# A change to a kernel

A Trainium2 kernel in raw Bass. Each change is traced through the code before it is run; then its result is given, and at the end why.

## The inputs

From the reference program:

~~~python
kernel_name = 'mk_prb_d1_jaxref_r4_2d5e0e'
~~~

The reference program's inputs, by name, type and shape:

~~~text
L0_attn_x: float32 [2, 2048, 512]
L0_attn_Wq: float32 [16, 32, 32]
L0_attn_Wdkv: float32 [16, 128, 32]
L0_attn_Wuk: float32 [16, 128, 32]
L0_attn_Wuv: float32 [16, 128, 32]
L0_attn_ln_g: float32 [16, 128]
L0_attn_ln_b: float32 [16, 128]
L0_attn_Wo_h: float32 [16, 32, 32]
L0_attn_Wo: float32 [512, 512]
L0_attn_bo: float32 [512]
L0_ffn_gate_w: float32 [512, 8]
L0_ffn_gate_b: float32 [8]
L0_ffn_expert_w: float32 [8, 512, 512]
L0_ffn_expert_b: float32 [8, 512]
~~~

## The kernel

This version passes the check below. Parts that the changes do not touch are left out, as marked.

~~~python
import numpy as np
import concourse.bass as bass
from concourse import mybir
from contextlib import ExitStack
def layer_kernel(nc, x, Wq, Wdkv, Wuk, Wuv, ln_g, ln_b, Wo_h, Wo, bo,
                 gate_w, gate_b, expert_w, expert_b, out):
    f32, f16, u32, i32 = mybir.dt.float32, mybir.dt.float16, mybir.dt.uint32, mybir.dt.int32
    ALU, ACT, AX = mybir.AluOpType, mybir.ActivationFunctionType, mybir.AxisListType.X
    ds = bass.ds
    B, S, E = x.shape
    H, L, HD = Wdkv.shape
    NE = gate_w.shape[1]
    P = 128
    KB = E // P
    HK = P // HD
    CH = 512
    CT = CH // P
    NC = S // CH
    ST = S // P
    BH = B * H
    V1 = HD + 1
    SCALE = 1.0 / float(L) ** 0.5
    WS = 256.0
    TOP = 2
    NT = B * ST
    PT = -(-(NT * TOP + NE - 1) // 2) * 2
    MS = 64.0
    AHEAD_G = 4
    LOWEST = -3.0e38
    FAR = 32768.0
    EPS = 1e-5
    q_dram = nc.dram_tensor("q_pieces", (2, BH * HD, S), f16, kind="Internal").ap()
    k_dram = nc.dram_tensor("k_pieces", (2, BH * HD, S), f16, kind="Internal").ap()
    v_dram = nc.dram_tensor("v_rows", (BH, P, ST, V1), f32, kind="Internal").ap()
    xn_dram = nc.dram_tensor("xn_rows", (NT * P, 2 * E), f16, kind="Internal").ap()
    id_dram = nc.dram_tensor("token_of_place", (P * PT, 1), u32, kind="Internal").ap()
    y_dram = nc.dram_tensor("expert_rows", (PT * P, E), f32, kind="Internal").ap()
    ctx = ExitStack()
    with ctx:
        def sb(name, shape, dt):
            return ctx.enter_context(nc.sbuf_tensor(name, shape, dt))
        def sem(name):
            return ctx.enter_context(nc.semaphore(name))
# ... lines 44 to 50 left out
        bv_bc = sb("bv_bc", [P, E], f32)
        ident = sb("ident", [P, P], f32)
        ident16 = sb("ident16", [P, P], f16)
        tri = sb("tri", [P, P], f32)
# ... lines 55 to 58 left out
        eps = sb("eps", [P, 1], f32)
        ws_col = sb("ws_col", [P, 1], f32)
        deny = sb("deny", [P, P], f16)
        later = sb("later", [P, 2, 2 * P], f16)
        iota = sb("iota", [P, PT], f32)
        chosen = sb("chosen", [P, TOP, NT, NE], f16)
        place = sb("place", [P, TOP, NT], u32)
        place_at = sb("place_at", [P, TOP, NT], u32)
# ... lines 67 to 69 left out
        token_id = sb("token_id", [P, NT], u32)
        cur = sb("cur", [P, 2 * TOP], u32)
        cur_id = sb("cur_id", [P, AHEAD_G], u32)
        ids = sb("ids", [P, PT], u32)
        x_g0 = sb("x_g0", [P, 2 * E], f16)
        def carve(arena):
            at = [0]
            def take(n, dt=f32):
                w = n if dt == f32 else n // 2
                a = arena[:, at[0]:at[0] + w]
                at[0] += w
                assert at[0] <= arena.shape[1], at[0]
                return a if dt == f32 else a.bitcast(dt)
            return take
# ... lines 84 to 126 left out
        probs = [tB(2 * CH) for _ in range(4)]
        q_st = [tB(S, f16) for _ in range(2)]
        k_st = [tB(S, f16) for _ in range(2)]
        v_sb = [tB(ST * V1).rearrange("p (j f) -> p j f", j=ST) for _ in range(2)]
        ot = [tB(CH) for _ in range(2)]
        PMS = 6
        pm = sb("pm", [P, NC, CT, PMS], f32)
        mx = sb("mx", [P, NC, CT], f32)
        mx16 = sb("mx16", [P, NC, CT], f16)
        half_b = sb("half_b", [P, CT, V1], f32)
# ... lines 137 to 154 left out
        acc = [tD(E) for _ in range(B)]
        y_g = [[tD(E) for _ in range(TOP)] for _ in range(B)]
        x_g = [x_g0[:, :]] + [y_g[q // 2][q % 2].bitcast(f16) for q in range(1, AHEAD_G)]
        junk = bv_bc[:, :].rearrange("p (r c) -> p r c", r=CT)
        PS = ctx.enter_context(nc.psum_tensor("PS", [P, 8, CH], f32))
        s = {n: sem(n) for n in (
            "eb_done w_in wqo_in g_in wo_in gate_in bias_in boc_done bob_ps bob_done zeroed consts wc_ps wc_done gw_done fold_ps fold_done bk_ps bk_done bv_ps bv_done "
            "wot_ps wot_done comb_ps comb_hi comb_done gates_done dve0 "
            "bd_done x_in0 x_in1 stage_in0 stage_in1 stage_free pool_link mv_done sd4_done xn_done xh_done xl_done tp_ps "
            "xt_done y_ps q_ps g_ps prod_done var_done sd_done rs_done xr_done tr2_ps xrt_done qh_done ql_done "
            "k_ps kh_done kl_done vv_ps v_done lg_done dve_rows dve_gates x_out0 x_out1 q_out0 q_out1 k_out0 k_out1 v_out0 v_out1 "
            "ld0 ld1 b_zero s1_ps s1_done mx_done m_ps m_done s2_ps exp_done pv_done ot_done tr_ps norm_done dveB "
            "counted cnt_ps cnt_done placed dveR id_zero id_done ids_in "
            "cur_done xg_in0 xg_in1 xg_in2 xg_in3 gt_ps gT_done z_ps half_done y_done y_st0 y_st1 "
            "xc_in0 xc_in1 o_hi_done o_lo_done otp_ps oT_done proj_ps yg_in0 yg_in1 gather_at acc_done out_done0 out_done1 dveE dve_z"
        ).split()}
        def linker(engine, semaphore, base=0):
            n = [0]
            def link(ins):
                n[0] += 1
                ins.then_inc(semaphore, 1)
                engine.wait_ge(semaphore, count(base + n[0]))
            return link, n
        START = 4
        FROM_ZERO = ("id_zero", "id_done", "ids_in", "xg_in0", "xg_in1", "xg_in2", "xg_in3",
                     "yg_in0", "yg_in1")
        def count(n):
            return n + START
        def start(engine, part):
            for semaphore in [s[name] for name in s if name not in FROM_ZERO][part::5]:
                engine.sem_inc(semaphore, START)
        def wait_stored(engine):
            for h in range(2):
                engine.wait_ge(s[f"q_out{h}"], count(16 * 2 * B * NC))
                engine.wait_ge(s[f"k_out{h}"], count(16 * 2 * B * NC))
                engine.wait_ge(s[f"x_out{h}"], count(16 * B * NC))
                engine.wait_ge(s[f"v_out{h}"], count(16 * NC))
# ... lines 192 to 200 left out
        PER_IT = B * CT
        def ahead_tile(i, p, o, more):
            q = p + o
            if q < 0 or (q >= PER_IT and not more):
                return None
            ii = i + q // PER_IT
            q %= PER_IT
            return ii * PER_IT + q, q // CT, q % CT, ii
        def run_tiles(engine, step):
            for p in range(-ROWS_AHEAD, 0):
                step(0, p, True)
            with engine.Fori(0, NC - 1) as i:
                for p in range(PER_IT):
                    step(i, p, True)
            for p in range(PER_IT):
                step(NC - 1, p, False)
        QUERIES_AHEAD, TURN_AHEAD, ROWS_AHEAD = 2, 3, 4
# ... lines 218 to 229 left out
        UNITS = head_units()
        NU = len(UNITS)
        LAST = {max(k for k, un in enumerate(UNITS) if un[0] == c): c for c in range(NC)}
        FIRST = {min(k for k, un in enumerate(UNITS) if un[0] == c): c for c in range(NC)}
        PIECES = [(i, p, min(CH, P * (i + 1) - CH * p)) for i in range(ST) for p in range(i // CT + 1)]
        NP_ = len(PIECES)
        PV_LAG = 2
        S1_FROM = 5
        LEAD = range(PV_LAG + 1)
        SPAN = range(PV_LAG + 1, 2 * NU + PV_LAG + 1)
        EARLY = NP_ - 2 * S1_FROM
        def slot_pieces(k):
            if k < S1_FROM:
                return [(0, EARLY + 2 * k), (0, EARLY + 2 * k + 1)]
            return [(1, 2 * (k - S1_FROM)), (1, 2 * (k - S1_FROM) + 1)]
        CHUNK_END = {max(n for n, pc in enumerate(PIECES) if pc[0] // CT == c): c for c in range(NC)}
        def slot_max_rows(k):
            done = slot_pieces(k - 1) if k else []
            return [(ahead, CHUNK_END[n]) for ahead, n in done if n in CHUNK_END]
        assert 2 * (NU - S1_FROM) == EARLY and (NP_ - 1) // 2 * 2 + 1 == NP_ - 1
        def free_bank(kk):
            return 7 - UNITS[(kk - PV_LAG) % NU][0] % 2
        @block.sync
        def _(sp):
            start(sp, 0)
# ... lines 255 to 264 left out
            def step(i, p, more):
                at = ahead_tile(i, p, 1, more)
                if at:
                    n, u, tl, ii = at
                    sp.wait_ge(s["stage_free"], count(n - 1))
                    sp.dma_start(stage[tl % 2], ew_v[:, ds(ii * B + u, 1), tl, :].rearrange("p e o -> p (e o)")
                                 ).then_inc(s[f"stage_in{tl % 2}"], 16)
                at = ahead_tile(i, p, ROWS_AHEAD - 1, more)
                if at and at[2] == CT - 1 and more:
                    n, u, tl, ii = at
                    sp.wait_ge(s["xn_done"], count(n + 1))
                    sp.dma_start(x_in[u], x_v[u][:, ds((ii + 1) * CT, CT), :]).then_inc(s[f"x_in{u}"], 16)
                at = ahead_tile(i, p, 0, more)
                if at and at[2] % 2:
                    n, u, tl, ii = at
                    h = tl // 2
                    sp.wait_ge(s["kl_done"], count(n + 1))
                    for z, a in enumerate((k_hi, k_lo)):
                        sp.dma_start(k_v[z][u][:, :, ds(ii * CH + h * 2 * P, 2 * P)],
                                     a[:, :, h * 2 * P:(h + 1) * 2 * P]).then_inc(s[f"k_out{h}"], 16)
                    if tl == CT - 1:
                        sp.wait_ge(s["v_done"], count(n + 1))
                        sp.dma_start(v_v[u][:, :, ds(ii * (CT * V1), CT * V1)],
                                     v_st[u].rearrange("p h t f -> p h (t f)")).then_inc(s[f"v_out{u}"], 16)
                at = ahead_tile(i, p, ROWS_AHEAD, more)
                if at and at[2] % 2:
                    n, u, tl, ii = at
                    h = tl // 2
                    sp.wait_ge(s["xl_done"], count(n + 1))
                    sp.dma_start(xn_v[u][:, ds(ii * CT + h * 2, 2), :],
                                 x16[:, h * 2:h * 2 + 2].rearrange("p t z c -> p t (z c)")).then_inc(s[f"x_out{h}"], 16)
                at = ahead_tile(i, p, QUERIES_AHEAD, more)
                if at and at[2] % 2:
                    n, u, tl, ii = at
                    h = tl // 2
                    sp.wait_ge(s["ql_done"], count(n + 1))
                    for z, a in enumerate((q_hi, q_lo)):
                        sp.dma_start(q_v[z][u][:, :, ds(ii * CH + h * 2 * P, 2 * P)],
                                     a[:, :, h * 2 * P:(h + 1) * 2 * P]).then_inc(s[f"q_out{h}"], 16)
            run_tiles(sp, step)
            wait_stored(sp)
            def load_head(bh, u):
                for st, dram, order in ((q_st[u], q_dram, (0, 0, 1)), (k_st[u], k_dram, (0, 1, 0))):
                    for g, z in enumerate(order):
                        sp.dma_start(st[HD * g:HD * (g + 1), :], dram[z][ds(bh * HD, HD), :]).then_inc(s[f"ld{u}"], 16)
                sp.dma_start(v_sb[u], v_dram[ds(bh, 1), :, :, :].rearrange("o r j f -> (o r) j f")).then_inc(s[f"ld{u}"], 16)
            sp.wait_ge(s["stage_free"], count(NT))
            load_head(0, 0)
            load_head(1, 1)
            with sp.Fori(0, BH // 2 - 1) as it:
                for u in range(2):
                    sp.wait_ge(s["pv_done"], count(NU * (it * 2 + u + 1)))
                    load_head(it * 2 + u + 2, u)
            with sp.Fori(0, PT // 2) as i:
                for u in range(2):
                    sp.wait_ge(s["y_done"], count(i * 2 + u + 1))
                    sp.dma_start(y_dram[ds((i * 2 + u) * P, P), :], y_sb[u]).then_inc(s[f"y_st{u}"], 16)
            def residual(i, u):
                sp.dma_start(xc[u], xc_v[u][ds(i, 1), :, :].rearrange("t p d -> (t p) d")).then_inc(s[f"xc_in{u}"], 16)
            def result(i, u):
                sp.wait_ge(s["acc_done"], count(i * B + u + 1))
                sp.dma_start(out_v[u][ds(i, 1), :, :].rearrange("t p d -> (t p) d"), acc[u]).then_inc(s[f"out_done{u}"], 16)
            for u in range(B):
                residual(0, u)
# ... lines 329 to 337 left out
        def _(pool):
# ... lines 339 to 365 left out
            g.affine_select(out=deny[:], in_=deny[:], compare_op=ALU.not_equal, fill=FAR, base=0,
                            pattern=[[-1, P]], channel_multiplier=1)
            g.affine_select(out=later[:], in_=later[:], compare_op=ALU.is_ge, fill=-FAR, base=0,
                            pattern=[[-P, 2], [1, 2 * P]], channel_multiplier=-1).then_inc(s["consts"], 1)
            base = _n[0]
            def step(i, p, more):
                at = ahead_tile(i, p, 0, more)
                if at:
                    n, u, tl, ii = at
                    lnk, cnt = linker(pool, s["pool_link"], n + base)
                    w = stage[tl % 2]
                    pool.wait_ge(s[f"stage_in{tl % 2}"], count((ii * (PER_IT // 2) + u * (CT // 2) + tl // 2 + 1) * 16))
                    hi = w_hi[:, ds(ii * B + u, 1), tl * E:(tl + 1) * E].rearrange("p e c -> p (e c)")
                    lo = w_lo[:, ds(ii * B + u, 1), tl * E:(tl + 1) * E].rearrange("p e c -> p (e c)")
                    g.tensor_tensor(hi, w, ws_col[:].to_broadcast([P, E]), ALU.mult)
                    lnk(g.tensor_tensor(w, w, ws_col[:].to_broadcast([P, E]), ALU.mult))
                    g.tensor_tensor(lo, w, hi, ALU.subtract).then_inc(s["stage_free"], 1)
                    assert cnt[0] == 1
                at = ahead_tile(i, p, QUERIES_AHEAD, more)
                if at:
                    n, u, tl, ii = at
                    pool.wait_ge(s["rs_done"], count(n + 1))
                    pool.wait_ge(s["tr2_ps"], count(n - 1))
                    g.tensor_tensor(xr[tl % 2].rearrange("p (h d) -> p h d", h=H), xn[:, tl, :].rearrange("p (h d) -> p h d", h=H),
                                    rs[tl % 2][:].unsqueeze(2).to_broadcast([P, H, HD]), ALU.mult).then_inc(s["xr_done"], 1)
            assert CT == KB
            run_tiles(pool, step)
            pool.dma_start(id_dram.rearrange("(p t) o -> p (t o)", p=P), zero_ids[:]).then_inc(s["id_zero"], 16)
            pool.wait_ge(s["id_zero"], 16)
            pool.wait_ge(s["placed"], count(1))
            with pool.Fori(0, NT) as i:
                g.tensor_copy(cur[:, 0:TOP], place_at[:, :, ds(i, 1)].rearrange("p k o -> p (k o)"))
                g.tensor_copy(cur_id[:, 0:1], token_id[:, ds(i, 1)])
                g.drain()
                for k in range(TOP):
                    g.indirect_dma_start(out=id_dram, out_offset=bass.IndirectOffsetOnAxis(ap=cur[:, k:k + 1], axis=0),
                                         in_=cur_id[:, 0:1], in_offset=None).then_inc(s["id_done"], 16)
                pool.wait_ge(s["id_done"], (i + 1) * (16 * TOP))
            pool.wait_ge(s["id_done"], 16 * TOP * NT)
            pool.dma_start(ids[:], id_dram.rearrange("(p t) o -> p (t o)", p=P)).then_inc(s["ids_in"], 16)
            pool.wait_ge(s["ids_in"], 16)
            def gathers(i, first):
                for q in range(AHEAD_G):
                    n = i * AHEAD_G + q
                    if first and q == 1:
                        pool.wait_ge(s["norm_done"], count(NC * BH))
                    pool.wait_ge(s["gt_ps"], count(n - AHEAD_G + 1))
                    g.tensor_copy(cur_id[:, q:q + 1], ids[:, ds(n, 1)]).then_inc(s["cur_done"], 1)
                    pool.wait_ge(s["cur_done"], count(n + 1))
                    pool.sem_inc(s["gather_at"], 1)
                    g.indirect_dma_start(out=x_g[q], out_offset=None, in_=xn_dram,
                                         in_offset=bass.IndirectOffsetOnAxis(ap=cur_id[:, q:q + 1], axis=0)
                                         ).then_inc(s[f"xg_in{q}"], 16)
# ... lines 419 to 436 left out
        def _(act):
# ... lines 438 to 456 left out
            def spread(chunk):
                act.wait_ge(s["mv_done"], count(chunk + 1))
                a.activation(sd4[:], mv[:, :, 1], ACT.Sqrt, bias=eps[:]).then_inc(s["sd4_done"], 1)
            def step(i, p, more):
# ... lines 461 to 501 left out
                if at:
                    n, u, tl, ii = at
                    act.wait_ge(s["var_done"], count(n + 1))
                    act.wait_ge(s["rs_done"], count(n - 1))
                    a.activation(sd[tl % 2][:], var[tl % 2][:], ACT.Sqrt, bias=eps[:], scale=1.0 / WS).then_inc(s["sd_done"], 1)
                at = ahead_tile(i, p, ROWS_AHEAD + 1, more)
                if at and at[2] == 0:
                    spread(at[3] * B + at[1])
            spread(0)
            run_tiles(act, step)
            def max_row(sh, w, c, bank):
                act.wait_ge(s["m_ps"], count(sh * NC + c + 1))
                a.activation(q_st[w][3 * HD:3 * HD + 1, c * CH:(c + 1) * CH], PS[3 * HD:3 * HD + 1, bank, :],
                             ACT.Copy).then_inc(s["m_done"], 1)
            def heads(it, more, span):
                for kk in span:
                    if kk < 2 * NU or more:
                        c, j, (wa, wb), off, _m = UNITS[kk % NU]
                        act.wait_ge(s["s2_ps"], count(it * (2 * NU) + kk + 1))
                        act.wait_ge(s["pv_done"], count(it * (2 * NU) + kk - 3))
                        z = PS[:, 2 + 2 * (kk % 2):4 + 2 * (kk % 2), :].rearrange("p a s -> p (a s)")
                        a.activation(probs[kk % 4][:, 0:off + wb], z[:, 0:off + wb], ACT.Exp,
                                     scale=SCALE).then_inc(s["exp_done"], 1)
                        u, k = divmod(kk, NU)
                        for ahead, cc in slot_max_rows(k):
                            if u + ahead < 2 or more:
                                max_row(it * 2 + u + ahead, (u + ahead) % 2, cc, free_bank(kk))
                    pk = kk - PV_LAG
                    if 0 <= pk < 2 * NU and pk % NU in LAST:
                        q = (pk // NU) * NC + LAST[pk % NU]
                        act.wait_ge(s["pv_done"], count(it * (2 * NU) + pk + 1))
                        act.wait_ge(s["tr_ps"], count(it * (2 * NC) + q - 1))
                        a.activation(ot[q % 2][0:2 * HD + V1, :], PS[0:2 * HD + V1, 6 + q % 2, :], ACT.Copy).then_inc(s["ot_done"], 1)
            for c in range(NC - 1):
                max_row(0, 0, c, 7)
            heads(0, True, LEAD)
            with act.Fori(0, BH // 2 - 1) as it:
                heads(it, True, SPAN)
            heads(BH // 2 - 1, False, SPAN)
            def turned(n, u):
                act.wait_ge(s["gt_ps"], count(n + 1))
                act.wait_ge(s["z_ps"], count(n - 1))
                a.activation(xg_T[u].rearrange("p z k c -> p (z k c)"),
                             PS[:, 4 + 2 * u:6 + 2 * u, :].rearrange("p z c -> p (z c)"), ACT.Copy).then_inc(s["gT_done"], 1)
            with act.Fori(0, PT // 2) as i:
                for u in range(2):
                    turned(i * 2 + u, u)
            def first_piece(i, u):
                n = i * B + u
                act.wait_ge(s["otp_ps"], count(n - 1))
                a.activation(o16[u][:, 0].rearrange("p (h d) -> p h d", h=H),
                             attn[:, ds(i, 1), u * H:(u + 1) * H, :].rearrange("p t h d -> p (t h) d"),
                             ACT.Copy).then_inc(s["o_hi_done"], 1)
            def turned_heads(n, u):
                act.wait_ge(s["otp_ps"], count(n + 1))
                act.wait_ge(s["proj_ps"], count(n - 1))
                a.activation(oT[u].rearrange("p z k c -> p (z k c)"),
                             PS[:, 4 + 2 * u:6 + 2 * u, :].rearrange("p z c -> p (z c)"), ACT.Copy).then_inc(s["oT_done"], 1)
# ... lines 560 to 568 left out
        def _(dve):
# ... lines 570 to 585 left out
            def per_head(t):
                return t.rearrange("p (h d) -> p h d", h=H)
# ... lines 588 to 629 left out
            def step(i, p, more):
# ... lines 631 to 676 left out
                if at and at[2] == CT - 1:
                    lnk, cnt = linker(dve, s["dve_gates"], (ii * B + u) * 2)
                    dve.wait_ge(s["g_ps"], count(n + 1))
                    G = PS[:, 7, 0:CT * 2 * NE].rearrange("p (t z e) -> p t z e", t=CT, z=2)
# ... lines 681 to 738 left out
            for e in range(NE):
                lnk(v.scalar_tensor_tensor(out=r_exp, in0=iota[:], scalar=r_cum[:, e:e + 1], in1=r_exp,
                                           op0=ALU.is_ge, op1=ALU.add))
            v.tensor_scalar(expert_of[:], r_exp, float(NE - 1), None, ALU.min).then_inc(s["placed"], 1)
            dve.wait_ge(s["stage_free"], count(NT))
            wait_stored(dve)
            for w in range(2):
                v.memset(k_st[w][3 * HD:3 * HD + 1, :].bitcast(f32), float(np.full(2, -MS, np.float16).view(np.float32)[0]))
            v.memset(pm[:], LOWEST)
            v.memset(PS[:, 6:8, :], 0.0).then_inc(s["b_zero"], 1)
            dve.wait_ge(s["b_zero"], count(1))
            def piece(sh, n):
                i, p, w = PIECES[n]
                c, r = divmod(i, CT)
                seq = sh * NP_ + n
                dve.wait_ge(s["s1_ps"], count(seq + 1))
                bank = n % 2
                if p < i // CT:
                    ins = v.reduce_max(pm[:, c, r, p:p + 1], PS[:, bank, 0:w], AX)
                else:
                    v.reduce_max(pm[:, c, r, p:p + 1], PS[:, bank, 0:w - P + 1], AX)
                    ins = v.tensor_tensor_reduce(out=junk[:, r, :], in0=PS[:, bank, w - P:w], in1=tri[:], scale=1.0,
                                                 scalar=LOWEST, op0=ALU.add, op1=ALU.max,
                                                 accum_out=pm[:, c, r, PMS - 1:PMS])
                ins.then_inc(s["s1_done"], 1)
                if n in CHUNK_END:
                    dve.wait_ge(s["s1_done"], count(seq + 1))
                    v.reduce_max(mx[:, c, :], pm[:, c, :, :], AX).then_inc(s["mx_done"], 1)
                    dve.wait_ge(s["mx_done"], count((sh * NC + c) * 2 + 1))
                    v.tensor_scalar(mx16[:, c, :], mx[:, c, :], 1.0 / MS, None, ALU.mult).then_inc(s["mx_done"], 1)
            def norm(it, q):
                lnk, cnt = linker(dve, s["dveB"], (it * (2 * NC) + q) * 3)
                dve.wait_ge(s["tr_ps"], count(it * (2 * NC) + q + 1))
                T = PS[:, 6 + q % 2, 0:CT * (2 * HD + V1)].rearrange("p (t f) -> p t f", t=CT)
                dve.wait_ge(s["norm_done"], count(it * (2 * NC) + q))
                lnk(v.tensor_copy(half_b[:], T[:, :, 2 * HD:2 * HD + V1]))
                lnk(v.tensor_tensor(whole[:], T[:, :, 0:V1], half_b[:], ALU.add))
                lnk(v.reciprocal(rden[:], whole[:, :, HD:V1]))
                u, c = divmod(q, NC)
                v.tensor_tensor(attn[:, CT * c:CT * (c + 1), ds(it * 2 + u, 1), :].rearrange("p t o d -> p t (o d)"),
                                whole[:, :, 0:HD], rden[:].to_broadcast([P, CT, HD]), ALU.mult).then_inc(s["norm_done"], 1)
            def heads(it, more, span):
                for kk in span:
                    u, k = divmod(kk, NU)
                    if kk < 2 * NU or more:
                        for ahead, n in slot_pieces(k):
                            if u + ahead < 2 or more:
                                piece(it * 2 + u + ahead, n)
                    pk = kk - PV_LAG - 1
                    if pk >= 0 and pk % NU in LAST:
                        norm(it, (pk // NU) * NC + LAST[pk % NU])
            for n in range(EARLY):
                piece(0, n)
            heads(0, True, LEAD)
# ... lines 793 to 808 left out
            def second_piece(i, u):
                n = i * B + u
                dve.wait_ge(s["o_hi_done"], count(n + 1))
                v.tensor_tensor(o16[u][:, 1].rearrange("p (h d) -> p h d", h=H),
                                attn[:, ds(i, 1), u * H:(u + 1) * H, :].rearrange("p t h d -> p (t h) d"),
                                o16[u][:, 0].rearrange("p (h d) -> p h d", h=H), ALU.subtract).then_inc(s["o_lo_done"], 1)
# ... lines 815 to 833 left out
        def _(pe):
# ... lines 835 to 929 left out
            t.matmul(PS[:, 7, 0:NT * NE], upper[:], r_m16, start=True, stop=True)
            t.matmul(PS[:, 7, NT * NE:2 * NT * NE], ones16, r_m16, start=True, stop=True).then_inc(s["cnt_ps"], 1)
            pe.wait_ge(s["cnt_done"], count(1))
            pe.wait_ge(s["b_zero"], count(1))
            def piece(sh, w, n, first):
                i, p, wd = PIECES[n]
                if not (first and n < 2):
                    pe.wait_ge(s["s1_done"], count(sh * NP_ + n - 1))
                t.matmul(PS[:, n % 2, 0:wd], q_st[w][0:3 * HD, i * P:(i + 1) * P], k_st[w][0:3 * HD, p * CH:p * CH + wd],
                         start=True, stop=True).then_inc(s["s1_ps"], 1)
            def max_row(sh, w, c, normed, bank, copied):
                pe.wait_ge(s["mx_done"], count((sh * NC + c + 1) * 2))
                pe.wait_ge(s["ot_done"], count(copied))
                pe.wait_ge(s["norm_done"], count(normed))
                pe.wait_ge(s["m_done"], count(sh * NC + c))
                for r in range(CT):
                    last = t.matmul(PS[3 * HD:3 * HD + 1, bank, r * P:(r + 1) * P], mx16[:, c, r:r + 1], ident16[:],
                                    start=True, stop=True)
                last.then_inc(s["m_ps"], 1)
            def heads(it, more, span):
                made = 0
                rows = 0
                for kk in span:
                    u, k = divmod(kk, NU)
                    if kk < 2 * NU or more:
                        c, j, wds, off, diag = UNITS[k]
                        pe.wait_ge(s["exp_done"], count(it * (2 * NU) + kk - 1))
                        if k in FIRST:
                            pe.wait_ge(s["m_done"], count((it * 2 + u) * NC + c + 1))
                        z = PS[:, 2 + 2 * (kk % 2):4 + 2 * (kk % 2), :].rearrange("p a s -> p (a s)")
                        beside = [(ahead, n) for ahead, n in slot_pieces(k) if u + ahead < 2 or more]
                        if k == S1_FROM and beside:
                            pe.wait_ge(s[f"ld{1 - u}"], count((it + 1 + u) * LOADS))
                        for a in range(2):
                            at = a * off
                            last = t.matmul(z[:, at:at + wds[a]], k_st[u % 2][0:3 * HD + 1, (j + a) * P:(j + a + 1) * P],
                                            q_st[u % 2][0:3 * HD + 1, (c + 1) * CH - wds[a]:(c + 1) * CH],
                                            start=True, stop=not diag)
                            if diag:
                                wm = 2 * P if (c, j, a) == (0, 0, 1) else P
                                last = t.matmul(z[:, at:at + wm], deny[:], later[:, int(wm > P), 0:wm], start=False, stop=True)
                            if a == 0 and beside:
                                ahead, n = beside[0]
                                piece(it * 2 + u + ahead, (u + ahead) % 2, n, False)
                        last.then_inc(s["s2_ps"], 1)
                    else:
                        beside = []
                    pk = kk - PV_LAG
                    piece_first = 0 <= pk and (pk < 2 * NU or more) and pk % NU in FIRST
                    if beside and piece_first:
                        ahead, n = beside[1]
                        piece(it * 2 + u + ahead, (u + ahead) % 2, n, False)
                    if 0 <= pk and (pk < 2 * NU or more):
                        pu, p_ = divmod(pk, NU)
                        c, j, wds, off, _m = UNITS[p_]
                        pe.wait_ge(s["exp_done"], count(it * (2 * NU) + pk + 1))
                        if p_ in FIRST:
                            pe.wait_ge(s["norm_done"], count(it * (2 * NC) + pu * NC + c - 1))
                            pe.wait_ge(s["m_done"], count(it * (2 * NC) + NC - 1 + rows))
                        for a in range(2):
                            rows_ = slice(2 * HD * a, 2 * HD * a + V1)
                            last = t.matmul(PS[rows_, 6 + c % 2, CH - wds[a]:CH], v_sb[pu % 2][:, j + a, :],
                                            probs[pk % 4][:, a * off:a * off + wds[a]],
                                            start=p_ in FIRST, stop=p_ in LAST)
                        last.then_inc(s["pv_done"], 1)
                    if beside and not piece_first:
                        ahead, n = beside[1]
                        piece(it * 2 + u + ahead, (u + ahead) % 2, n, False)
                    if kk < 2 * NU or more:
                        for ahead, cc in slot_max_rows(k):
                            if u + ahead < 2 or more:
                                max_row(it * 2 + u + ahead, (u + ahead) % 2, cc, it * (2 * NC) + made, free_bank(kk),
                                        it * (2 * NC) + (pk // NU) * NC + UNITS[pk % NU][0])
                                rows += 1
                    tk = kk - PV_LAG - 1
                    if tk >= 0 and tk % NU in LAST:
                        q = (tk // NU) * NC + LAST[tk % NU]
                        pe.wait_ge(s["ot_done"], count(it * (2 * NC) + q + 1))
                        pe.wait_ge(s["m_done"], count(it * (2 * NC) + NC - 1 + rows))
                        for r in range(CT):
                            W_ = 2 * HD + V1
                            last = t.transpose(PS[:, 6 + q % 2, r * W_:(r + 1) * W_], ot[q % 2][0:W_, r * P:(r + 1) * P], ident[0:W_, 0:W_])
                        last.then_inc(s["tr_ps"], 1)
                        made += 1
            LOADS = 7 * 16
            pe.wait_ge(s["ld0"], count(LOADS))
            for n in range(EARLY):
                piece(0, 0, n, True)
                if n in CHUNK_END:
                    max_row(0, 0, CHUNK_END[n], 0, 7, 0)
            heads(0, True, LEAD)
            with pe.Fori(0, BH // 2 - 1) as it:
                heads(it, True, SPAN)
            heads(BH // 2 - 1, False, SPAN)
            pe.wait_ge(s["norm_done"], count(NC * BH))
            def turn(n, i, q):
                u = q % 2
# ... lines 1027 to 1079 left out
_INS = ["x", "Wq", "Wdkv", "Wuk", "Wuv", "ln_g", "ln_b", "Wo_h", "Wo", "bo", "gate_w", "gate_b", "expert_w", "expert_b"]
def kernel(L0_attn_x, L0_attn_Wq, L0_attn_Wdkv, L0_attn_Wuk, L0_attn_Wuv, L0_attn_ln_g, L0_attn_ln_b, L0_attn_Wo_h,
# ... lines 1082 to 1090 left out
    for name, value in zip(_INS, given):
        a = _np.ascontiguousarray(value)
        arrays[f"in_{name}"] = a
        args.append(nc.dram_tensor(f"in_{name}", a.shape, _mybir.dt.from_np(a.dtype), kind="ExternalInput").ap())
    out = nc.dram_tensor("out_0", tuple(L0_attn_x.shape), _mybir.dt.float32, kind="ExternalOutput").ap()
# ... lines 1096 to 1099 left out
~~~

## The check

Each version is built for the chip and then run in the instruction-level simulator with its race detector on. The run must end, and the outputs must be finite and agree with the reference within bounds. A version can fail by a data race, a semaphore race, a deadlock, NaN or inf, wrong values, a read of memory that it has not written, or a refusal by the build. The simulator fills memory that was never written with NaN and refuses most reads of bytes that still belong to an earlier tile.

## Change 1, to the kernel above

~~~diff
--- before.py
+++ after.py
@@ -59,7 +59,7 @@
         eps = sb("eps", [P, 1], f32)
         ws_col = sb("ws_col", [P, 1], f32)
         deny = sb("deny", [P, P], f16)
-        later = sb("later", [P, 2, 2 * P], f16)
+        later = sb("later", [P, P], f16)
         iota = sb("iota", [P, PT], f32)
         chosen = sb("chosen", [P, TOP, NT, NE], f16)
         place = sb("place", [P, TOP, NT], u32)
@@ -129,7 +129,7 @@
         k_st = [tB(S, f16) for _ in range(2)]
         v_sb = [tB(ST * V1).rearrange("p (j f) -> p j f", j=ST) for _ in range(2)]
         ot = [tB(CH) for _ in range(2)]
-        PMS = 6
+        PMS = NC
         pm = sb("pm", [P, NC, CT, PMS], f32)
         mx = sb("mx", [P, NC, CT], f32)
         mx16 = sb("mx16", [P, NC, CT], f16)
@@ -155,7 +155,6 @@
         acc = [tD(E) for _ in range(B)]
         y_g = [[tD(E) for _ in range(TOP)] for _ in range(B)]
         x_g = [x_g0[:, :]] + [y_g[q // 2][q % 2].bitcast(f16) for q in range(1, AHEAD_G)]
-        junk = bv_bc[:, :].rearrange("p (r c) -> p r c", r=CT)
         PS = ctx.enter_context(nc.psum_tensor("PS", [P, 8, CH], f32))
         s = {n: sem(n) for n in (
             "eb_done w_in wqo_in g_in wo_in gate_in bias_in boc_done bob_ps bob_done zeroed consts wc_ps wc_done gw_done fold_ps fold_done bk_ps bk_done bv_ps bv_done "
@@ -163,7 +162,8 @@
             "bd_done x_in0 x_in1 stage_in0 stage_in1 stage_free pool_link mv_done sd4_done xn_done xh_done xl_done tp_ps "
             "xt_done y_ps q_ps g_ps prod_done var_done sd_done rs_done xr_done tr2_ps xrt_done qh_done ql_done "
             "k_ps kh_done kl_done vv_ps v_done lg_done dve_rows dve_gates x_out0 x_out1 q_out0 q_out1 k_out0 k_out1 v_out0 v_out1 "
-            "ld0 ld1 b_zero s1_ps s1_done mx_done m_ps m_done s2_ps exp_done pv_done ot_done tr_ps norm_done dveB "
+            "ld0 ld1 b_zero s1_ps s1_done mx_done m16_done row_in0 row_in1 row_in2 row_in3 s2_ps exp_done mask_done "
+            "pv_done ot_done tr_ps halves_done norm_done dveB "
             "counted cnt_ps cnt_done placed dveR id_zero id_done ids_in "
             "cur_done xg_in0 xg_in1 xg_in2 xg_in3 gt_ps gT_done z_ps half_done y_done y_st0 y_st1 "
             "xc_in0 xc_in1 o_hi_done o_lo_done otp_ps oT_done proj_ps yg_in0 yg_in1 gather_at acc_done out_done0 out_done1 dveE dve_z"
@@ -234,21 +234,20 @@
         PIECES = [(i, p, min(CH, P * (i + 1) - CH * p)) for i in range(ST) for p in range(i // CT + 1)]
         NP_ = len(PIECES)
         PV_LAG = 2
-        S1_FROM = 5
-        LEAD = range(PV_LAG + 1)
-        SPAN = range(PV_LAG + 1, 2 * NU + PV_LAG + 1)
+        S1_FROM = 8
+        LEAD = range(PV_LAG + 2)
+        SPAN = range(PV_LAG + 2, 2 * NU + PV_LAG + 2)
         EARLY = NP_ - 2 * S1_FROM
+        DIAG = {k: d for d, k in enumerate(k for k, un in enumerate(UNITS) if un[4])}
+        ND = len(DIAG)
         def slot_pieces(k):
             if k < S1_FROM:
                 return [(0, EARLY + 2 * k), (0, EARLY + 2 * k + 1)]
             return [(1, 2 * (k - S1_FROM)), (1, 2 * (k - S1_FROM) + 1)]
         CHUNK_END = {max(n for n, pc in enumerate(PIECES) if pc[0] // CT == c): c for c in range(NC)}
-        def slot_max_rows(k):
-            done = slot_pieces(k - 1) if k else []
-            return [(ahead, CHUNK_END[n]) for ahead, n in done if n in CHUNK_END]
+        def slot_chunks(k):
+            return [(ahead, CHUNK_END[n]) for ahead, n in slot_pieces(k) if n in CHUNK_END]
         assert 2 * (NU - S1_FROM) == EARLY and (NP_ - 1) // 2 * 2 + 1 == NP_ - 1
-        def free_bank(kk):
-            return 7 - UNITS[(kk - PV_LAG) % NU][0] % 2
         @block.sync
         def _(sp):
             start(sp, 0)
@@ -308,13 +307,33 @@
                     for g, z in enumerate(order):
                         sp.dma_start(st[HD * g:HD * (g + 1), :], dram[z][ds(bh * HD, HD), :]).then_inc(s[f"ld{u}"], 16)
                 sp.dma_start(v_sb[u], v_dram[ds(bh, 1), :, :, :].rearrange("o r j f -> (o r) j f")).then_inc(s[f"ld{u}"], 16)
+            def max_row(sh, w, c):
+                sp.wait_ge(s["m16_done"], count(sh * NC + c + 1))
+                with nc.allow_non_contiguous_dma(reason="a column of maxima becomes a row"):
+                    for r in range(CT):
+                        sp.dma_start(q_st[w][3 * HD:3 * HD + 1, c * CH + r * P:c * CH + (r + 1) * P],
+                                     mx16[:, c, r:r + 1]).then_inc(s[f"row_in{c}"], 16)
+            def head_moves(sh, u, loads, more):
+                max_row(sh, u, 2)
+                if loads:
+                    sp.wait_ge(s["pv_done"], count(NU * sh))
+                    load_head(sh + 1, 1 - u)
+                max_row(sh, u, 3)
+                if more:
+                    max_row(sh + 1, 1 - u, 0)
+                    max_row(sh + 1, 1 - u, 1)
             sp.wait_ge(s["stage_free"], count(NT))
             load_head(0, 0)
             load_head(1, 1)
-            with sp.Fori(0, BH // 2 - 1) as it:
+            max_row(0, 0, 0)
+            max_row(0, 0, 1)
+            for u in range(2):
+                head_moves(u, u, u > 0, True)
+            with sp.Fori(1, BH // 2 - 1) as it:
                 for u in range(2):
-                    sp.wait_ge(s["pv_done"], count(NU * (it * 2 + u + 1)))
-                    load_head(it * 2 + u + 2, u)
+                    head_moves(it * 2 + u, u, True, True)
+            head_moves(BH - 2, 0, True, True)
+            head_moves(BH - 1, 1, False, False)
             with sp.Fori(0, PT // 2) as i:
                 for u in range(2):
                     sp.wait_ge(s["y_done"], count(i * 2 + u + 1))
@@ -366,7 +385,7 @@
             g.affine_select(out=deny[:], in_=deny[:], compare_op=ALU.not_equal, fill=FAR, base=0,
                             pattern=[[-1, P]], channel_multiplier=1)
             g.affine_select(out=later[:], in_=later[:], compare_op=ALU.is_ge, fill=-FAR, base=0,
-                            pattern=[[-P, 2], [1, 2 * P]], channel_multiplier=-1).then_inc(s["consts"], 1)
+                            pattern=[[-1, P]], channel_multiplier=1).then_inc(s["consts"], 1)
             base = _n[0]
             def step(i, p, more):
                 at = ahead_tile(i, p, 0, more)
@@ -393,16 +412,44 @@
             pool.dma_start(id_dram.rearrange("(p t) o -> p (t o)", p=P), zero_ids[:]).then_inc(s["id_zero"], 16)
             pool.wait_ge(s["id_zero"], 16)
             pool.wait_ge(s["placed"], count(1))
-            with pool.Fori(0, NT) as i:
-                g.tensor_copy(cur[:, 0:TOP], place_at[:, :, ds(i, 1)].rearrange("p k o -> p (k o)"))
-                g.tensor_copy(cur_id[:, 0:1], token_id[:, ds(i, 1)])
-                g.drain()
-                for k in range(TOP):
-                    g.indirect_dma_start(out=id_dram, out_offset=bass.IndirectOffsetOnAxis(ap=cur[:, k:k + 1], axis=0),
-                                         in_=cur_id[:, 0:1], in_offset=None).then_inc(s["id_done"], 16)
-                pool.wait_ge(s["id_done"], (i + 1) * (16 * TOP))
+            def write_id(n):
+                k, i = n % TOP, n // TOP
+                g.indirect_dma_start(out=id_dram, out_offset=bass.IndirectOffsetOnAxis(ap=place_at[:, k, i:i + 1], axis=0),
+                                     in_=token_id[:, i:i + 1], in_offset=None).then_inc(s["id_done"], 16)
+            def small_max(sh, c):
+                pool.wait_ge(s["mx_done"], count(sh * NC + c + 1))
+                pool.wait_ge(s[f"row_in{c}"], count(sh * 16 * CT))
+                g.tensor_scalar(mx16[:, c, :], mx[:, c, :], 1.0 / MS, None, ALU.mult).then_inc(s["m16_done"], 1)
+            nought = g.to_reg(0.0)
+            def mask(it, kk):
+                c, j, _w, off, _m = UNITS[kk % NU]
+                pool.wait_ge(s["exp_done"], count(it * (2 * NU) + kk + 1))
+                both = probs[kk % 4][:, 0:2 * off].rearrange("p (a s) -> p a s", a=2)
+                wm, step = (2 * P, -P) if (c, j) == (0, 0) else (P, 0)
+                g.affine_select(out=both[:, :, 0:wm], in_=both[:, :, 0:wm], compare_op=ALU.is_ge, fill=nought, base=0,
+                                pattern=[[step, 2], [1, wm]], channel_multiplier=-1).then_inc(s["mask_done"], 1)
+            def heads(it, more, span, ids_from):
+                for n, kk in enumerate(span):
+                    if kk < 2 * NU or more:
+                        u, k = divmod(kk, NU)
+                        if k in DIAG:
+                            mask(it, kk)
+                        for ahead, c in slot_chunks(k):
+                            if u + ahead < 2 or more:
+                                small_max(it * 2 + u + ahead, c)
+                    if ids_from is not None and ids_from + n < TOP * NT:
+                        write_id(ids_from + n)
+            for c in range(NC - 1):
+                small_max(0, c)
+            heads(0, True, LEAD, None)
+            heads(0, True, SPAN, 0)
+            heads(1, True, SPAN, len(SPAN))
+            assert 2 * len(SPAN) >= TOP * NT
             pool.wait_ge(s["id_done"], 16 * TOP * NT)
             pool.dma_start(ids[:], id_dram.rearrange("(p t) o -> p (t o)", p=P)).then_inc(s["ids_in"], 16)
+            with pool.Fori(2, BH // 2 - 1) as it:
+                heads(it, True, SPAN, None)
+            heads(BH // 2 - 1, False, SPAN, None)
             pool.wait_ge(s["ids_in"], 16)
             def gathers(i, first):
                 for q in range(AHEAD_G):
@@ -509,10 +556,6 @@
                     spread(at[3] * B + at[1])
             spread(0)
             run_tiles(act, step)
-            def max_row(sh, w, c, bank):
-                act.wait_ge(s["m_ps"], count(sh * NC + c + 1))
-                a.activation(q_st[w][3 * HD:3 * HD + 1, c * CH:(c + 1) * CH], PS[3 * HD:3 * HD + 1, bank, :],
-                             ACT.Copy).then_inc(s["m_done"], 1)
             def heads(it, more, span):
                 for kk in span:
                     if kk < 2 * NU or more:
@@ -522,18 +565,19 @@
                         z = PS[:, 2 + 2 * (kk % 2):4 + 2 * (kk % 2), :].rearrange("p a s -> p (a s)")
                         a.activation(probs[kk % 4][:, 0:off + wb], z[:, 0:off + wb], ACT.Exp,
                                      scale=SCALE).then_inc(s["exp_done"], 1)
-                        u, k = divmod(kk, NU)
-                        for ahead, cc in slot_max_rows(k):
-                            if u + ahead < 2 or more:
-                                max_row(it * 2 + u + ahead, (u + ahead) % 2, cc, free_bank(kk))
                     pk = kk - PV_LAG
                     if 0 <= pk < 2 * NU and pk % NU in LAST:
                         q = (pk // NU) * NC + LAST[pk % NU]
                         act.wait_ge(s["pv_done"], count(it * (2 * NU) + pk + 1))
                         act.wait_ge(s["tr_ps"], count(it * (2 * NC) + q - 1))
                         a.activation(ot[q % 2][0:2 * HD + V1, :], PS[0:2 * HD + V1, 6 + q % 2, :], ACT.Copy).then_inc(s["ot_done"], 1)
-            for c in range(NC - 1):
-                max_row(0, 0, c, 7)
+                    hk = kk - PV_LAG - 2
+                    if hk >= 0 and hk % NU in LAST:
+                        q = (hk // NU) * NC + LAST[hk % NU]
+                        act.wait_ge(s["tr_ps"], count(it * (2 * NC) + q + 1))
+                        act.wait_ge(s["norm_done"], count(it * (2 * NC) + q))
+                        T = PS[:, 6 + q % 2, 0:CT * (2 * HD + V1)].rearrange("p (t f) -> p t f", t=CT)
+                        a.activation(half_b[:], T[:, :, 2 * HD:2 * HD + V1], ACT.Copy).then_inc(s["halves_done"], 1)
             heads(0, True, LEAD)
             with act.Fori(0, BH // 2 - 1) as it:
                 heads(it, True, SPAN)
@@ -750,28 +794,18 @@
             def piece(sh, n):
                 i, p, w = PIECES[n]
                 c, r = divmod(i, CT)
-                seq = sh * NP_ + n
-                dve.wait_ge(s["s1_ps"], count(seq + 1))
-                bank = n % 2
-                if p < i // CT:
-                    ins = v.reduce_max(pm[:, c, r, p:p + 1], PS[:, bank, 0:w], AX)
-                else:
-                    v.reduce_max(pm[:, c, r, p:p + 1], PS[:, bank, 0:w - P + 1], AX)
-                    ins = v.tensor_tensor_reduce(out=junk[:, r, :], in0=PS[:, bank, w - P:w], in1=tri[:], scale=1.0,
-                                                 scalar=LOWEST, op0=ALU.add, op1=ALU.max,
-                                                 accum_out=pm[:, c, r, PMS - 1:PMS])
-                ins.then_inc(s["s1_done"], 1)
+                dve.wait_ge(s["s1_ps"], count(sh * NP_ + n + 1))
+                v.reduce_max(pm[:, c, r, p:p + 1], PS[:, n % 2, 0:w], AX).then_inc(s["s1_done"], 1)
                 if n in CHUNK_END:
-                    dve.wait_ge(s["s1_done"], count(seq + 1))
+                    dve.wait_ge(s["s1_done"], count(sh * NP_ + n + 1))
+                    dve.wait_ge(s["m16_done"], count(sh * NC + c + 1 - NC))
                     v.reduce_max(mx[:, c, :], pm[:, c, :, :], AX).then_inc(s["mx_done"], 1)
-                    dve.wait_ge(s["mx_done"], count((sh * NC + c) * 2 + 1))
-                    v.tensor_scalar(mx16[:, c, :], mx[:, c, :], 1.0 / MS, None, ALU.mult).then_inc(s["mx_done"], 1)
             def norm(it, q):
-                lnk, cnt = linker(dve, s["dveB"], (it * (2 * NC) + q) * 3)
+                lnk, cnt = linker(dve, s["dveB"], (it * (2 * NC) + q) * 2)
                 dve.wait_ge(s["tr_ps"], count(it * (2 * NC) + q + 1))
+                dve.wait_ge(s["halves_done"], count(it * (2 * NC) + q + 1))
                 T = PS[:, 6 + q % 2, 0:CT * (2 * HD + V1)].rearrange("p (t f) -> p t f", t=CT)
                 dve.wait_ge(s["norm_done"], count(it * (2 * NC) + q))
-                lnk(v.tensor_copy(half_b[:], T[:, :, 2 * HD:2 * HD + V1]))
                 lnk(v.tensor_tensor(whole[:], T[:, :, 0:V1], half_b[:], ALU.add))
                 lnk(v.reciprocal(rden[:], whole[:, :, HD:V1]))
                 u, c = divmod(q, NC)
@@ -784,9 +818,9 @@
                         for ahead, n in slot_pieces(k):
                             if u + ahead < 2 or more:
                                 piece(it * 2 + u + ahead, n)
-                    pk = kk - PV_LAG - 1
-                    if pk >= 0 and pk % NU in LAST:
-                        norm(it, (pk // NU) * NC + LAST[pk % NU])
+                    hk = kk - PV_LAG - 2
+                    if hk >= 0 and hk % NU in LAST:
+                        norm(it, (hk // NU) * NC + LAST[hk % NU])
             for n in range(EARLY):
                 piece(0, n)
             heads(0, True, LEAD)
@@ -935,88 +969,64 @@
                 i, p, wd = PIECES[n]
                 if not (first and n < 2):
                     pe.wait_ge(s["s1_done"], count(sh * NP_ + n - 1))
-                t.matmul(PS[:, n % 2, 0:wd], q_st[w][0:3 * HD, i * P:(i + 1) * P], k_st[w][0:3 * HD, p * CH:p * CH + wd],
-                         start=True, stop=True).then_inc(s["s1_ps"], 1)
-            def max_row(sh, w, c, normed, bank, copied):
-                pe.wait_ge(s["mx_done"], count((sh * NC + c + 1) * 2))
-                pe.wait_ge(s["ot_done"], count(copied))
-                pe.wait_ge(s["norm_done"], count(normed))
-                pe.wait_ge(s["m_done"], count(sh * NC + c))
-                for r in range(CT):
-                    last = t.matmul(PS[3 * HD:3 * HD + 1, bank, r * P:(r + 1) * P], mx16[:, c, r:r + 1], ident16[:],
-                                    start=True, stop=True)
-                last.then_inc(s["m_ps"], 1)
+                diag = p == i // CT
+                last = t.matmul(PS[:, n % 2, 0:wd], q_st[w][0:3 * HD, i * P:(i + 1) * P], k_st[w][0:3 * HD, p * CH:p * CH + wd],
+                                start=True, stop=not diag)
+                if diag:
+                    last = t.matmul(PS[:, n % 2, wd - P:wd], deny[:], later[:], start=False, stop=True)
+                last.then_inc(s["s1_ps"], 1)
             def heads(it, more, span):
-                made = 0
-                rows = 0
                 for kk in span:
                     u, k = divmod(kk, NU)
+                    beside = []
                     if kk < 2 * NU or more:
-                        c, j, wds, off, diag = UNITS[k]
+                        c, j, wds, off, _m = UNITS[k]
                         pe.wait_ge(s["exp_done"], count(it * (2 * NU) + kk - 1))
                         if k in FIRST:
-                            pe.wait_ge(s["m_done"], count((it * 2 + u) * NC + c + 1))
+                            pe.wait_ge(s[f"row_in{c}"], count((it * 2 + u + 1) * 16 * CT))
                         z = PS[:, 2 + 2 * (kk % 2):4 + 2 * (kk % 2), :].rearrange("p a s -> p (a s)")
                         beside = [(ahead, n) for ahead, n in slot_pieces(k) if u + ahead < 2 or more]
                         if k == S1_FROM and beside:
                             pe.wait_ge(s[f"ld{1 - u}"], count((it + 1 + u) * LOADS))
                         for a in range(2):
-                            at = a * off
-                            last = t.matmul(z[:, at:at + wds[a]], k_st[u % 2][0:3 * HD + 1, (j + a) * P:(j + a + 1) * P],
+                            last = t.matmul(z[:, a * off:a * off + wds[a]], k_st[u % 2][0:3 * HD + 1, (j + a) * P:(j + a + 1) * P],
                                             q_st[u % 2][0:3 * HD + 1, (c + 1) * CH - wds[a]:(c + 1) * CH],
-                                            start=True, stop=not diag)
-                            if diag:
-                                wm = 2 * P if (c, j, a) == (0, 0, 1) else P
-                                last = t.matmul(z[:, at:at + wm], deny[:], later[:, int(wm > P), 0:wm], start=False, stop=True)
+                                            start=True, stop=True)
                             if a == 0 and beside:
                                 ahead, n = beside[0]
                                 piece(it * 2 + u + ahead, (u + ahead) % 2, n, False)
                         last.then_inc(s["s2_ps"], 1)
-                    else:
-                        beside = []
                     pk = kk - PV_LAG
-                    piece_first = 0 <= pk and (pk < 2 * NU or more) and pk % NU in FIRST
-                    if beside and piece_first:
-                        ahead, n = beside[1]
-                        piece(it * 2 + u + ahead, (u + ahead) % 2, n, False)
                     if 0 <= pk and (pk < 2 * NU or more):
                         pu, p_ = divmod(pk, NU)
                         c, j, wds, off, _m = UNITS[p_]
-                        pe.wait_ge(s["exp_done"], count(it * (2 * NU) + pk + 1))
+                        if p_ in DIAG:
+                            pe.wait_ge(s["mask_done"], count((it * 2 + pu) * ND + DIAG[p_] + 1))
+                        else:
+                            pe.wait_ge(s["exp_done"], count(it * (2 * NU) + pk + 1))
                         if p_ in FIRST:
                             pe.wait_ge(s["norm_done"], count(it * (2 * NC) + pu * NC + c - 1))
-                            pe.wait_ge(s["m_done"], count(it * (2 * NC) + NC - 1 + rows))
                         for a in range(2):
                             rows_ = slice(2 * HD * a, 2 * HD * a + V1)
                             last = t.matmul(PS[rows_, 6 + c % 2, CH - wds[a]:CH], v_sb[pu % 2][:, j + a, :],
                                             probs[pk % 4][:, a * off:a * off + wds[a]],
                                             start=p_ in FIRST, stop=p_ in LAST)
                         last.then_inc(s["pv_done"], 1)
-                    if beside and not piece_first:
+                    if beside:
                         ahead, n = beside[1]
                         piece(it * 2 + u + ahead, (u + ahead) % 2, n, False)
-                    if kk < 2 * NU or more:
-                        for ahead, cc in slot_max_rows(k):
-                            if u + ahead < 2 or more:
-                                max_row(it * 2 + u + ahead, (u + ahead) % 2, cc, it * (2 * NC) + made, free_bank(kk),
-                                        it * (2 * NC) + (pk // NU) * NC + UNITS[pk % NU][0])
-                                rows += 1
                     tk = kk - PV_LAG - 1
                     if tk >= 0 and tk % NU in LAST:
                         q = (tk // NU) * NC + LAST[tk % NU]
                         pe.wait_ge(s["ot_done"], count(it * (2 * NC) + q + 1))
-                        pe.wait_ge(s["m_done"], count(it * (2 * NC) + NC - 1 + rows))
                         for r in range(CT):
                             W_ = 2 * HD + V1
                             last = t.transpose(PS[:, 6 + q % 2, r * W_:(r + 1) * W_], ot[q % 2][0:W_, r * P:(r + 1) * P], ident[0:W_, 0:W_])
                         last.then_inc(s["tr_ps"], 1)
-                        made += 1
             LOADS = 7 * 16
             pe.wait_ge(s["ld0"], count(LOADS))
             for n in range(EARLY):
                 piece(0, 0, n, True)
-                if n in CHUNK_END:
-                    max_row(0, 0, CHUNK_END[n], 0, 7, 0)
             heads(0, True, LEAD)
             with pe.Fori(0, BH // 2 - 1) as it:
                 heads(it, True, SPAN)
~~~

### Trace

1. The diff, hunk by hunk.
 - `later` becomes [P, P], `PMS` becomes NC, and the `junk` alias goes.
 - Semaphores: `m_ps` and `m_done` go; `m16_done`, `row_in0..3`, `mask_done` and `halves_done` come.
 - `S1_FROM` goes 5 to 8, `LEAD`/`SPAN` split at PV_LAG + 2, and `DIAG`, `ND` and `slot_chunks` are new.
 - SP: rows of maxima go to `q_st` partition 3*HD by DMA; head loads are reordered.
 - Pool: the `later` pattern changes, ids are scattered from `place_at`/`token_id`, and `mx16` and a causal mask on `probs` are computed here.
 - ACT: `max_row` goes; a copy into `half_b` comes at lag 4.
 - DVE: one reduce per piece, no `mx16`; norm moves to lag 4.
 - PE: the mask matmul moves from z to the pieces (banks 0 and 1); row matmuls go; new waits.

2. Sizes. `max_row(..., 3)` and `c*CH` suggest NC = 4. The assert `CT == KB` gives E = 512, and the take sizes fit HD = 32, H = 16, B = 2, so ST = 16, NT = 32, BH = 32. `PIECES` has 4*(1+2+3+4) = 40 entries. `2 * (NU - S1_FROM) == EARLY` with EARLY = 40 - 16 = 24 gives NU = 20, which is also 2+4+6+8 units of two key tiles. CHUNK_END is {3:0, 11:1, 23:2, 39:3}. LEAD is kk 0..3, SPAN is kk 4..43.

3. Is the new piece mask right? `deny` holds FAR on its diagonal; `later` now keeps p - f >= 0 and fills -FAR elsewhere. The product is -2^30 where key f exceeds query p, in the last P columns of the diagonal piece. `stop=not diag` followed by `start=False` on the same columns accumulates. The zeroing of `later` is in left-out lines. The orientation closes.

4. Is the probability mask right? z has keys on partitions, so `s - p >= 0` keeps queries at or after the key. For (0, 0), step -P gives s - 128 - p for a = 1, which removes the first 128 columns as the old `later[:, 1]` did. PE waits `mask_done` at (it*2+pu)*8 + DIAG + 1, and Pool issues in the same kk order. ACT reuses `probs[kk % 4]` only after `pv_done` of kk - 4. This closes.

5. Is `mx16` guarded? Pool waits `mx_done` sh*4+c+1 and `row_in{c}` sh*64, so the four DMAs of the previous head on that chunk have fully landed; the Trainium skill's DMA page says only the full increment means landed, and each wait here is at a full group of four. SP waits `m16_done` sh*4+c+1. DVE overwrites `mx[:, c]` after `m16_done` of head sh-1. `pm[:, c]` is rewritten after an `s1_ps` that PE sends after its `row_in{c}` wait, which descends from the old `mx_done`. No open access.

6. Do SP's loads keep order? head_moves(sh) waits `pv_done` 20*sh before load_head(sh+1) into the other buffers. The heads run 0, 1, then Fori(1, 15) gives 2..29, then 30, 31. `ld` is needed at PE slot 8, and the load is released at slot 1. Rows: chunk 3 ends in slot 7 and is needed at its FIRST; the next head's chunks 0, 1 and 2 end at slots 9, 13 and 19. No cycle.

7. Id scatter: `write_id` covers n = 0..39 and 40..79, cut at 64; the only wait is for 16*64, the total. `placed` orders `place_at`. `token_id` is written in left-out lines.

8. Now the loop split on each engine, since LEAD and SPAN moved by one. For an iteration with `more`, SPAN ends at kk = 43 and the next iteration starts at kk = 4. Every lagged action must therefore cover its index across that seam.
 - PE PV: pk = kk - 2, condition `pk < 2 * NU or more`. LEAD does 0..1 and SPAN does 2..41; 40 and 41 are the next head's 0 and 1. Covered.
 - PE transposes: tk = kk - 3, condition only `tk >= 0`. LEAD reaches 0, SPAN 1..40. Covered.
 - ACT half copies and DVE norm: hk = kk - 4, SPAN 0..39. Covered.
 - ACT `ot` copy: `pk = kk - PV_LAG`, `if 0 <= pk < 2 * NU and pk % NU in LAST:`. LEAD does 0..1, SPAN 2..39; 40 and 41 fail the guard, which has no `or more`.

9. Does a skipped index matter? In the old split SPAN was 3..42, so ACT's pk ran 1..40 and only 40 (unit 0) was skipped. Now 41 is skipped too, which is unit 1 of the next head pair. The question is whether 1 is in `LAST`.
 `head_units` is left out. The printed lines bear on it: `tr_ps`, `ot_done` and `norm_done` are counted as q = u*NC + c in issue order, so chunks finish in ascending order. The old `copied` argument, `(pk // NU) * NC + UNITS[pk % NU][0]`, together with `free_bank`, treats one chunk as open at a time with all earlier ones copied. Chunk 0 has four key tiles, taken as j and j + 1, hence two units, k = 0 and 1. So LAST is {1:0, 5:1, 11:2, 19:3}.

10. By hand. LEAD, kk = 3: pk = 1, ACT copies q = 0, and `ot_done` has 1 step. it = 0: pk = 5, 11, 19, 25, 31, 39 add q = 1, 2, 3, 5, 6, 7, and pk = 21 adds q = 4, so 8 steps. At kk = 43, pk = 41 and `41 < 40` is false: no copy. it = 1 begins at kk = 4 with pk = 2, not in LAST.
 PE, it = 1, kk = 4: tk = 1 is in LAST, q = 0, and it runs `pe.wait_ge(s["ot_done"], count(it * (2 * NC) + q + 1))`, that is 9 steps. Only 8 exist.

11. Can a later copy supply the ninth? ACT's next one in it = 1 is pk = 5 at kk = 7, q = 1. Before it, ACT must pass the exp of kk = 5, which waits `s2_ps` 40 + 6; PE sends that in slot 5, after the blocked slot 4. So ACT stops at kk = 5, PE at kk = 4, DVE in its slot-5 pieces, and Pool and SP behind them. The wait cannot be met.

12. Weighing. Masks, row DMAs, counters and buffer reuse closed in steps 3 to 7. The `[P, 1]` to `[1, P]` DMA shape and `fill=nought` are builder questions that remain a small risk. The missed `ot` copy for chunk 0 of head 2 does not depend on timing. The run is expected to stop for ever in the second loop trip, with PE waiting on `ot_done`.

Verdict before the run: it deadlocks (chance of passing: 4 in 100).

### Result

The version deadlocked.

~~~text
DeadlockException: Deadlock detected!
simulate(): machine quiescent with 14 timeline(s) still parked — deadlock:
  Core 0: PE waits for ACT, ACT waits for PE.
  The program has branches, so an instruction said to be still to come may never run.
  Core 0: PE is stuck at I-5693 (Matmult, kernel.py:1024): ot_done (Sem185) is 12 and must be >= 13. ACT I-2267 (Activation, kernel.py:573) adds 1 on each pass of its loop, and ACT is stuck in that loop at I-2239; 13 more instructions would add to it.
  Core 0: ACT is stuck at I-2239 (RegisterAlu, just before kernel.py:566): s2_ps (Sem181) is 49 and must be >= 50. PE I-5677 (Matmult, kernel.py:992) adds 1 on each pass of its loop, and PE is stuck in that loop at I-5693; 75 more instructions would add to it.
  Core 0: DVE is stuck at I-3536 (TensorReduce, kernel.py:798): s1_ps (Sem173) is 118 and must be >= 119. PE I-5676 (Matmult, kernel.py:973) adds 1 on each pass of its loop, and PE is stuck in that loop at I-5693; 127 more instructions would add to it.
  C
~~~

## Trying a fix

Steps 8 to 11 found it. PE's `ot_done` at 12, wanting 13, is 8 copies, wanting 9, above `START`; ACT's `s2_ps` at 49, wanting 50, is kk = 5 of trip 1. The ACT guard must admit pk = 41 when `more` holds, as PE's does.

~~~diff
--- before.py
+++ after.py
@@ -567,5 +567,5 @@
                                      scale=SCALE).then_inc(s["exp_done"], 1)
                     pk = kk - PV_LAG
-                    if 0 <= pk < 2 * NU and pk % NU in LAST:
+                    if 0 <= pk and (pk < 2 * NU or more) and pk % NU in LAST:
                         q = (pk // NU) * NC + LAST[pk % NU]
                         act.wait_ge(s["pv_done"], count(it * (2 * NU) + pk + 1))
~~~

At kk = 43 ACT now copies q = 8 after `pv_done` 42 and `tr_ps` 7 of the trip, both reached by PE in slot 43 or before. Each trip adds 8 to `ot_done`, so q = 0 of the next trip finds its ninth. The last trip has `more` false and no PV of unit 41, so no extra copy. The other lagged guards already cover the seam. What remains is a race or value fault that the stop hid. Chance of passing: 84 in 100.

The patched version passed the check.

The run confirms the one-line patch: the check passes with the new split, the row DMAs and Pool's mask all kept. It cures the fault by restoring the missing copy; the only waits that it adds are the two that stand before that copy. No other printed guard needs mending, since PE's PV guard admits the next pair and the rest reach their indices. That unit 1 closes chunk 0 rests on left-out `head_units`. The patched version was not run on a chip.

## Why change 1 failed

The rule comes from the code: a lagged action must cover, exactly once, each index at which it has work across the seam between one run of `heads` and the next, either at the end of one span or at the start of the following one.

Before the change SPAN ended at kk = 42, so ACT's guard dropped pk = 40 alone, and that unit closes no chunk. The position of the split protected the guard.

The increments of `ot_done` still to come lie behind ACT's own wait on PE, so by the code a chip would hang too (not run).

The trace in hindsight. The real cause was reached before the run. Steps 8 and 10 decided it, and both hold on recount, as does step 11's stopping place for ACT, PE and DVE. Step 9 inferred `LAST` from the left-out `head_units`; the deadlock and the pass of the patched version bear out that unit 1 closes chunk 0. Step 2's sizes were also inferred; the message agrees with the counts per pair but does not show BH = 32. Step 12's doubts over the row DMA and `fill=nought` are settled by the patched version, which built and passed. Steps 3 and 7 rested partly on left-out writers, and the pass shows no fault there.

To carry over. When a software-pipelined loop's split point moves, recompute for every engine the lagged indices at the end of one trip and the start of the next. A guard that drops the indices past the seam was harmless only while none of them had work to do.
